# A change to a kernel

A Trainium2 kernel in raw Bass. Each change is traced through the code before it is run; then its result is given, and at the end why.

## The inputs

The reference program's inputs, by name, type and shape:

~~~text
x: float32 [64, 256, 256]
adj: int32 [64, 256, 256]
L0_gnn_W: float32 [256, 256]
L0_gnn_a: float32 [512, 1]
L0_ffn_W_in: float32 [256, 1160]
L0_ffn_conv_w: float32 [640, 4]
L0_ffn_conv_b: float32 [640]
L0_ffn_dt_bias: float32 [8]
L0_ffn_A_log: float32 [8]
L0_ffn_D: float32 [8]
L0_ffn_norm_w: float32 [512]
L0_ffn_W_out: float32 [512, 256]
L0_ffn_W_lin: float32 [256, 256]
L0_ffn_b_lin: float32 [256]
L1_gnn_adj: float32 [1]
L1_gnn_weight: float32 [4, 256, 256]
L1_gnn_bias: float32 [256]
L1_ffn_gate_w: float32 [256, 8]
L1_ffn_gate_b: float32 [8]
L1_ffn_w1: float32 [8, 256, 1024]
L1_ffn_b1: float32 [8, 1024]
L1_ffn_w2: float32 [8, 1024, 256]
L1_ffn_b2: float32 [8, 256]
~~~

## The kernel

This version passes the check below. Parts that the changes do not touch are left out, as marked.

~~~python
from contextlib import ExitStack
import concourse.bass as bass
from concourse import mybir
ALU = mybir.AluOpType
ACT = mybir.ActivationFunctionType
F32 = mybir.dt.float32
BF16 = mybir.dt.bfloat16
I32 = mybir.dt.int32
F32R = mybir.dt.float32r
AX = mybir.AxisListType
P = 128
EPS = 1e-5
# ... lines 13 to 15 left out
def need(eng, sem, n):
    if isinstance(n, int) and n <= 0:
        return
    eng.wait_ge(sem, n)
class Chain:
    def __init__(self, sem, per):
        self.sem, self.per, self.n = sem, per, 0
    def start(self):
        self.n = 0
    def link(self, eng, ins, b, carrier=None):
# ... lines 26 to 33 left out
def graph_mamba_moe(nc, io, out):
    x_d, xt_d, adj_d, adjt_d = io["x"], io["xT"], io["adj"], io["adjT"]
    NB, N, D = x_d.shape
    T = N // P
    DK = D // P
    DIN = io["L0_ffn_W_out"].shape[0]
    H = io["L0_ffn_D"].shape[0]
    HD = DIN // H
    XB = DIN // P
    CONVC = io["L0_ffn_conv_w"].shape[0]
    TAPS = io["L0_ffn_conv_w"].shape[1]
    NS = (CONVC - DIN) // 2
    CB = CONVC // P
    R = io["L1_gnn_weight"].shape[0]
    E = io["L1_ffn_gate_w"].shape[1]
# ... lines 49 to 53 left out
    TG = 2
    GROUP = TG * P
# ... lines 56 to 60 left out
    GT = GB * T
# ... lines 62 to 68 stand in the diff
    TRI = N + P
    ctx = ExitStack()
    with ctx:
        ctx.enter_context(nc.allow_non_contiguous_dma(reason="a few small vectors, one value to a partition"))
        def sb(name, shape, dt=F32):
# ... lines 74 to 80 stand in the diff
        identb = sb("identb", [P, P], BF16)
# ... lines 82 to 91 left out
        ones_row = sb("ones_row", [P, N])
# ... lines 93 to 101 stand in the diff
        conv_w = sb("conv_w", [P, CB, TAPS])
        conv_b = sb("conv_b", [P, CB])
        dt_b = sb("dt_b", [P, 1])
        a_log = sb("a_log", [P, 1])
# ... lines 106 to 116 stand in the diff
        lim = sb("lim", [P, GT, E])
        base = sb("base", [P, E])
        tokf = sb("tokf", [P, GT])
        ids_init = sb("ids_init", [P, (SLOTS + SPARE) // P], I32)
        tile_no = sb("tile_no", [P, TILES])
        part_no = sb("part_no", [P, 1])
# ... lines 123 to 142 stand in the diff
        bT, cT = sb("bT", [NS, N]), sb("cT", [NS, N])
# ... lines 144 to 151 left out
        junk = decay[:, :, :].rearrange("p h n -> p (h n)")[:, 0:2 * DK * D].rearrange(
# ... lines 153 to 159 stand in the diff
        masks = sb("masks", [P, T, R, N], F32R)
        hT = sb("hT", [P, DK, R * N])
# ... lines 162 to 168 stand in the diff
        cum, cumo, limo = (sb(n_, [P, GT, E]) for n_ in ("cum", "cumo", "limo"))
        lmax, gsum, grec, gmax, rmax, prb, slot1, lm, kept, tr1, df, kd = (
            sb(n_, [P, GT]) for n_ in
            ("lmax", "gsum", "grec", "gmax", "rmax", "prb", "slot1", "lm", "kept", "tr1", "df", "kd"))
# ... lines 173 to 179 stand in the diff
        b1 = [a[:, DK * FF:WUP] for a in w_up]
        w2 = [a[:, 0:FB * D].rearrange("p (f d) -> p f d", f=FB) for a in w_dn]
        b2 = [a[:, FB * D:WDN] for a in w_dn]
        load, over = sb("load", [P, E]), sb("over", [P, E, TE])
        filled, ends, gaps, skip = (sb(n_, [P, E]) for n_ in ("filled", "ends", "gaps", "skip"))
        skips, rowf, rowi = sb("skips", [P, 1]), sb("rowf", [P, 1]), sb("rowi", [P, 1], I32)
        past = decay[:, :, :].rearrange("p h n -> p (h n)")[:, FB * GROUP:FB * GROUP + TILES * E].rearrange(
# ... lines 187 to 193 stand in the diff
        xgn = xdt[:, 0, :].rearrange("p (j d) -> p j d", d=D)
        xgT = zs[:, 0:DK, :]
        yo = [hT[:, i, 0:TG * D].rearrange("p (j d) -> p j d", d=D) for i in range(2)]
# ... lines 197 to 203 left out
        gat_in, mix_in, out_in, rel_in = map(sem, ("gat_in", "mix_in", "out_in", "rel_in"))
# ... lines 205 to 210 stand in the diff
        ch1, ch1b, ch2, ch3, ch4, chr_ = (Chain(sem(n_), k_) for n_, k_ in
                                     (("dve_gat", 5), ("dve_gat_norm", 2), ("dve_mamba", 5), ("dve_rel", 2),
                                      ("dve_row", 2), ("dve_route", 12)))
        w_sum_made, w_gc_ready, xt_in, noedge_ready, wh_made, wh_ready, s12_ready, s2_made, z_ready = map(
            sem, ("w_sum_made", "w_gc_ready", "xt_in", "noedge_ready", "wh_made", "wh_ready", "s12_ready", "s2_made", "z_ready"))
        e_ready, prob_ready, prob_turned, probT_ready, hp_made, x1_ready, xn1_ready, xn1_turned, xn1T_ready = map(
            sem, ("e_ready", "prob_ready", "prob_turned", "probT_ready", "hp_made", "x1_ready", "xn1_ready",
                  "xn1_turned", "xn1T_ready"))
        x1b_ready, proj_made, tap_ready, conv_ready, dt_act, dt_ready, cs_ready, zs_ready, bc_ready, xs_ready = map(
            sem, ("x1b_ready", "proj_made", "tap_ready", "conv_ready", "dt_act", "dt_ready", "cs_ready", "zs_ready",
                  "bc_ready", "xs_ready"))
        g_made, g_ready, x_turned, xdt_ready, expo_made, decay_ready, m_ready, y_made = map(
            sem, ("g_made", "g_ready", "x_turned", "xdt_ready", "expo_made", "decay_ready",
                  "m_ready", "y_made"))
        yd_ready, yz_ready, y2_ready, y2h_ready, y2s_ready, out_made, x2_ready = map(
            sem, ("yd_ready", "yz_ready", "y2_ready", "y2h_ready", "y2s_ready", "out_made", "x2_ready"))
# ... lines 227 to 235 stand in the diff
        dn_in = [sem(f"dn_in{i}") for i in range(2)]
        gath = [sem(f"gath{i}") for i in range(RING)]
        put = [sem(f"put{i}") for i in range(2)]
        owner_ready, w_row_ready, rowi_ready, idr_in, idr_ready, ids_turned, ids_ready = map(
            sem, ("owner_ready", "w_row_ready", "rowi_ready", "idr_in", "idr_ready", "ids_turned", "ids_ready"))
        xgn_ready, xg_turned, xgT_ready, up_made, hid_ready, down_made, sum_ready, yo_ready = map(
            sem, ("xgn_ready", "xg_turned", "xgT_ready", "up_made", "hid_ready", "down_made", "sum_ready", "yo_ready"))
        che, chp = Chain(sem("dve_expert"), 5), Chain(sem("dve_plan"), 10)
        def by_tile(a):
            return a.rearrange("(t p) d -> p t d", p=P)
        def col(a):
            return a.rearrange("(h o) -> h o", o=1)
# ... lines 248 to 254 stand in the diff
            (w_in, by_tile(io["L0_ffn_W_in"])),
            (w_dt, by_tile(io["dt_w"])),
            (dt_b, col(io["dt_bias"])),
            (a_log, col(io["A_log"])),
            (conv_w, by_tile(io["L0_ffn_conv_w"])),
# ... lines 260 to 275 stand in the diff
            for dst, src in pairs:
                eng.dma_start(dst[:] if not isinstance(dst, bass.AP) else dst, src).then_inc(done, 16)
        def is_first(b):
            return isinstance(b, int) and b == 0
        x_v = x_d.rearrange("b (t p) d -> b p t d", p=P)
# ... lines 281 to 283 left out
        rows_v = rows_d.rearrange("(b t p) d -> b p t d", t=T, p=P)
        prk_v = rows_d.rearrange("(g t p) d -> g p t d", t=GT, p=P)
        prk_t = rows_d.rearrange("(t p) d -> p t d", p=P)
# ... lines 287 to 311 left out
        def routed(g):
            return GT * g if not isinstance(g, int) else min(GT * g, NT // P if g == GROUPS else NT // P - T)
# ... lines 314 to 324 left out
        def _(sp):
            load_all(sp, gat_loads, gat_in)
            def step(b1_, b2_, b3_, turn_):
                if b1_ is not None:
                    need(sp, noedge_ready, b1_)
                    sp.dma_start(adj[:], adj_v[b1_]).then_inc(adj_in, 16)
# ... lines 331 to 333 left out
                if b2_ is not None:
                    need(sp, masks_ready, b2_)
                    sp.dma_start(adjt[:], adjt_v[b2_]).then_inc(adjt_in, 16)
                if b3_ is not None:
# ... lines 338 to 351 stand in the diff
        def _(pool):
# ... lines 353 to 394 left out
            def step(b1_, b2_, b3_, turn_):
                if b1_ is not None:
                    rsqrt(0, b1_)
                if turn_ is not None:
                    g_, i, n = turn_
                    if not (isinstance(g_, int) and g_ == 0):
                        share = {GROUPS - 2: [GT], GROUPS - 1: [GT - T]}.get(g_, [T, T]) if isinstance(g_, int) else [T, T]
                        if share[i]:
                            place(g_ - 1, sum(share[:i]), sum(share[:i + 1]))
                if b3_ is not None:
                    pool.wait_ge(part_v, b3_ + 1)
# ... lines 406 to 411 stand in the diff
                    pool.wait_ge(x1_ready, b2_ + 1)
# ... lines 413 to 505 left out
        def _(act):
            def copy(dst, src):
                return nc.scalar.activation(dst, src, ACT.Copy)
            def tap(c, b):
                src = bank[6][:, 0:N] if c == XB else bank[3 + c // 2][:, (c % 2) * N:(c % 2 + 1) * N]
                return nc.scalar.activation(conv[:, c, :], src, ACT.Identity, bias=conv_b[:, c:c + 1],
                                            scale=conv_w[:, c, TAPS - 1:TAPS])
            act.dma_start(xT[:], xt_v[0]).then_inc(xt_in, 16)
            def h_part(i, b):
                d, c = i // 2, i % 2
                need(act, gy_made, b)
                act.wait_ge(h_made, 4 * b + i + 1)
# ... lines 518 to 524 stand in the diff
                    if is_first(b2_):
                        act.wait_ge(mix_in, 16 * len(mix_loads))
# ... lines 527 to 532 left out
                    nc.scalar.activation(dt_exp[:], dt_abs[:], ACT.Exp, scale=-1.0).then_inc(dt_act, 1)
# ... lines 534 to 551 left out
                if b1_ is not None:
                    act.wait_ge(rstd_ready[0], b1_ + 1)
                    act.wait_ge(wh_made, b1_ + 1)
# ... lines 555 to 561 stand in the diff
                    h_part(2, b3_)
# ... lines 563 to 568 left out
                if b2_ is not None:
# ... lines 570 to 575 left out
                    nc.scalar.activation(xs[:], conv[:, 0:XB, :], ACT.Silu).then_inc(xs_ready, 1)
                    act.wait_ge(proj_made, 5 * b2_ + 5)
                    nc.scalar.activation(zs[:, 2:4, :], bank[2][:, :], ACT.Silu).then_inc(zs_ready, 1)
                if b1_ is not None:
                    act.wait_ge(s2_made, b1_ + 1)
                    need(act, e_ready, b1_)
                    for t in range(T):
# ... lines 583 to 590 stand in the diff
                    act.wait_ge(g_made, b2_ + 1)
                    need(act, m_ready, 4 * b2_)
                    copy(g[:], bank[5][:, 0:TRI + T * H]).then_inc(g_ready, 1)
                if b1_ is not None:
# ... lines 595 to 602 left out
                    copy(probT[:], bank[0][:, :]).then_inc(probT_ready, 1)
                if b2_ is not None:
                    for h in range(H):
                        act.wait_ge(expo_made, 8 * b2_ + h + 1)
# ... lines 607 to 615 stand in the diff
                        act.wait_ge(proj_made, 5 * b2_ + 5)
                    copy(xn1T[:], bank[5][:, :]).then_inc(xn1T_ready, 1)
# ... lines 618 to 623 left out
                if turn_ is not None and turn_[1] == turn_[2] - 1:
                    g_, i, n = turn_
# ... lines 626 to 646 left out
        def _(dve):
# ... lines 648 to 664 left out
            for u in range(H // 4):
# ... lines 666 to 686 stand in the diff
                chain.link(dve, ins, b)
                v.tensor_scalar(ve[i][:], mv[i][:, :, 1], EPS, None, ALU.add).then_inc(var_ready[i], 1)
# ... lines 689 to 695 stand in the diff
                src = bank[6][:, 0:N] if c == XB else bank[3 + c // 2][:, (c % 2) * N:(c % 2 + 1) * N]
                first = {XB: 0, 0: 3, 1: 6, 2: 9, 3: 12}[c]
                for k in range(1, TAPS):
                    v.scalar_tensor_tensor(conv[:, c, k:N], src[:, 0:N - k], conv_w[:, c, TAPS - 1 - k:TAPS - k],
                                           conv[:, c, k:N], ALU.mult, ALU.add).then_inc(conv_ready, 1)
# ... lines 701 to 746 left out
            def step(b1_, b2_, b3_, turn_):
# ... lines 748 to 762 left out
                if b2_ is not None:
# ... lines 764 to 766 left out
                        taps(c, b2_)
# ... lines 768 to 774 stand in the diff
                        dve.wait_ge(a_ready, 1)
# ... lines 776 to 788 left out
                if b1_ is not None:
# ... lines 790 to 799 left out
                    v.tensor_scalar(nmax[:], emax[:], -1.0, None, ALU.mult).then_inc(e_ready, 1)
                if is_first(b1_):
                    dve.wait_ge(out_in, 16 * len(out_loads))
                    for c in range(XB):
                        ins = v.tensor_scalar(w_out[:, c, :], w_out[:, c, :], norm_w[:, c:c + 1], None, ALU.mult)
                    ins.then_inc(w_out_scaled, 1)
                if b2_ is not None:
                    dve.wait_ge(g_ready, b2_ + 1)
                    need(dve, y_made, 2 * b2_)
# ... lines 809 to 815 left out
                if b3_ is not None:
                    dve.wait_ge(gy_made, b3_ + 1)
# ... lines 818 to 825 stand in the diff
                if b2_ is not None:
                    weigh(range(2, 4), b2_)
                if b1_ is not None:
                    dve.wait_ge(prob_ready, b1_ + 1)
                    ch1.link(dve, v.reciprocal(rsum[:], esum[:]), b1_)
                    if is_first(b1_):
                        dve.wait_ge(w_out_turned, 1)
# ... lines 833 to 850 stand in the diff
                if b2_ is not None:
                    for u in range(2):
# ... lines 853 to 855 left out
                        for j in (2 * u, 2 * u + 1):
                            ins = v.scalar_tensor_tensor(y[:, j, :], xs[:, j, :], d_col[:, j:j + 1],
                                                         bank[2 + u][:, (j % 2) * N:(j % 2 + 1) * N], ALU.mult,
                                                         ALU.add)
                        ins.then_inc(yd_ready, 1)
                        dve.wait_ge(yd_ready, 2 * b2_ + 1 + u)
# ... lines 862 to 874 stand in the diff
                if b2_ is not None:
                    dve.wait_ge(out_made, b2_ + 1)
                    v.tensor_scalar(ve[4][:], bank[5][:, 0:T], 1.0 / DIN, EPS, ALU.mult, ALU.add).then_inc(var_ready[4], 1)
                    dve.wait_ge(rstd_ready[4], b2_ + 1)
                    dve.wait_ge(x1b_ready, b2_ + 1)
# ... lines 880 to 886 stand in the diff
                    deviation(2, x2, ch3, b2_)
            rounds(dve, step)
            lk = lambda ins: chp.link(dve, ins, 0)
            dve.wait_ge(base_ready, GROUPS)
# ... lines 891 to 909 left out
            v.tensor_copy(idr_f, idr).then_inc(idr_ready, 1)
# ... lines 911 to 914 left out
            def normalise_group(n, q, lap):
                dve.wait_ge(gath[q], 16 * TG * (lap + 1))
# ... lines 917 to 923 stand in the diff
# ... lines 924 to 933 left out
# ... lines 934 to 940 stand in the diff
                che.link(dve, v.tensor_tensor(isnan, yo[i], yo[i], ALU.not_equal), n, carry)
# ... lines 942 to 944 left out
                v.tensor_tensor(yo[i], yo[i], xg[q][:, :, 0:D], ALU.add).then_inc(yo_ready, 1)
# ... lines 946 to 948 left out
        def _(pe):
            mm, turn = nc.tensor.matmul, nc.tensor.transpose
# ... lines 951 to 958 stand in the diff
                        ins = turn(dst[:, k * N + t * P:k * N + (t + 1) * P], src[:, t, k * P:(k + 1) * P], identf[:])
                return ins
            def project(dst, first):
                for k in range(DK):
                    ins = mm(dst, w_in[:, k, first:first + P], xn1T[:, k, :], start=k == 0, stop=k == DK - 1)
                return ins
# ... lines 965 to 972 stand in the diff
                             stop=k == DK - 1)
                return ins
# ... lines 975 to 981 stand in the diff
# ... lines 982 to 1006 left out
            def step(b1_, b2_, b3_, turn_):
                if b2_ is not None:
                    if is_first(b2_):
                        pe.wait_ge(mix_in, 16 * len(mix_loads))
# ... lines 1011 to 1017 stand in the diff
# ... lines 1018 to 1030 left out
                if is_first(b2_):
                    pe.wait_ge(conv_ready, 3)
                    pe.wait_ge(dt_act, 1)
                    pe.wait_ge(w_outT_ready, 1)
# ... lines 1035 to 1041 stand in the diff
                    attend(0, 0)
                    attend(1, 0).then_inc(wh_made, 1)
                if b3_ is not None:
                    if is_first(b3_):
                        pe.wait_ge(rel_in, 16 * len(rel_loads))
# ... lines 1047 to 1050 left out
                    pe.wait_ge(masks_ready, b3_ + 1)
# ... lines 1052 to 1058 stand in the diff
                            for part in range(2):
# ... lines 1060 to 1080 left out
                if b2_ is not None:
# ... lines 1082 to 1091 left out
                    for t in range(T):
                        for c in range(XB):
# ... lines 1094 to 1099 stand in the diff
                    pe.wait_ge(wh_ready, b1_ + 1)
# ... lines 1101 to 1105 left out
                if is_first(b1_):
                    pe.wait_ge(w_out_scaled, 1)
                    for k in range(DK):
# ... lines 1109 to 1114 stand in the diff
                    relate(1, range(2, R)).then_inc(gy_made, 1)
                if b2_ is not None:
                    expo(range(4, H), b2_)
                if b1_ is not None:
                    pe.wait_ge(probT_ready, b1_ + 1)
# ... lines 1120 to 1126 stand in the diff
                    pe.wait_ge(decay_ready, 8 * b2_ + 8)
                    for j in range(XB):
# ... lines 1129 to 1135 left out
                        if j % 2:
# ... lines 1137 to 1165 stand in the diff
                    if b1_ is not None:
# ... lines 1167 to 1171 left out
                if turn_ is not None and turn_[1] == turn_[2] - 1:
                    g_, i, n = turn_
# ... lines 1174 to 1224 left out
INPUTS = ['x', 'adj', 'L0_gnn_W', 'L0_gnn_a', 'L0_ffn_W_in', 'L0_ffn_conv_w', 'L0_ffn_conv_b', 'L0_ffn_dt_bias',
# ... lines 1226 to 1232 left out
def kernel(**inputs):
# ... lines 1234 to 1237 left out
    arrays, io = {}, {}
    given = {name: np.ascontiguousarray(inputs[name]) for name in INPUTS}
    given["adjT"] = np.ascontiguousarray(given["adj"].transpose(0, 2, 1))
    copies = P // given["L0_ffn_A_log"].shape[0]
    given["dt_bias"] = np.tile(given.pop("L0_ffn_dt_bias"), copies)
# ... lines 1243 to 1248 stand in the diff
    given["moe_dn"] = by_partition(w2, np.repeat(b2[:, None, :], P, axis=1))
    for name, a in given.items():
        arrays[f"in_{name}"] = a
        io[name] = nc.dram_tensor(f"in_{name}", a.shape, mybir.dt.from_np(a.dtype), kind="ExternalInput").ap()
# ... lines 1253 to 1259 left out
~~~

## The check

Each version is built for the chip and then run in the instruction-level simulator with its race detector on. The run must end, and the outputs must be finite and agree with the reference within bounds. A version can fail by a data race, a semaphore race, a deadlock, NaN or inf, wrong values, a read of memory that it has not written, or a refusal by the build. The simulator fills memory that was never written with NaN and refuses most reads of bytes that still belong to an earlier tile.

## Change 1, to the kernel above

~~~diff
--- before.py
+++ after.py
@@ -62,7 +62,8 @@
     GROUPS = NB // GB + 1
     WUP = D // P * FF + FB
     WDN = FB * D + D
-    ROW = D + 4
+    GX = D + E
+    ROW = GX + 4
     assert T == 2 and DK == 2 and XB == 4 and CB == XB + 1 and H == 2 * XB and 2 * NS == P
     assert R == 4 and E == 8 and CAP % GROUP == 0 and NT % GROUP == 0 and D % P == 0 and TILES <= P and NB % GB == 0 and NB >= 3 * GB
     EXPO = (2, 5, 3, 4)
@@ -74,7 +75,9 @@
             return ctx.enter_context(nc.sbuf_tensor(name, shape, dt))
         def sem(name):
             return ctx.enter_context(nc.semaphore(name))
-        bank = [ctx.enter_context(nc.psum_tensor(f"bank{i}", [P, 512], F32)) for i in range(8)]
+        bank = [ctx.enter_context(nc.psum_tensor(f"bank{i}", [P, 512], F32)) for i in range(6)]
+        bank67 = ctx.enter_context(nc.psum_tensor("bank67", [P, 2, 512], F32))
+        bank += [bank67[:, i, :] for i in range(2)]
         rows_d = nc.dram_tensor("token_rows", [NT, ROW], F32, kind="Internal").ap()
         ids_d = nc.dram_tensor("slot_ids", [SLOTS + SPARE + NT, 1], I32, kind="Internal").ap()
         identf = sb("identf", [P, P])
@@ -93,9 +96,9 @@
         mhalf = sb("mhalf", [P, T])
         BEATS = 384
         beats = sb("beats", [P, BEATS])
-        w_gat = sb("w_gat", [P, DK, D])
+        w_gat = sb("w_gat", [P, DK, GX])
         a_bc = sb("a_bc", [P, 2, D])
-        WS = D + 2
+        WS = GX + 2 + E
         w_gc = sb("w_gc", [P, DK, WS])
         w_in = sb("w_in", [P, DK, 2 * DIN + 2 * NS + H])
         w_dt = sb("w_dt", [P, DK, P])
@@ -106,11 +109,12 @@
         a_neg = sb("a_neg", [P, 2])
         d_col = sb("d_col", [P, XB])
         norm_w = sb("norm_w", [P, XB])
-        w_lin = sb("w_lin", [P, DK, D])
-        w_proj = sb("w_proj", [P, XB, D])
-        b_lin = sb("b_lin", [P, D])
-        w_rel = sb("w_rel", [P, R, DK, D])
-        b_rel = sb("b_rel", [P, D])
+        w_lin = sb("w_lin", [P, DK, GX])
+        w_proj = sb("w_proj", [P, XB, GX])
+        b_lin = sb("b_lin", [P, GX])
+        w_rel = sb("w_rel", [P, R, DK, GX])
+        b_rel = sb("b_rel", [P, GX])
+        b_cols = sb("b_cols", [P, 2, DK])
         gate_w = sb("gate_w", [P, DK, E])
         gate_b = sb("gate_b", [P, T, E])
         rev = sb("rev", [P, GT, E])
@@ -123,20 +127,20 @@
         steps = sb("steps", [P, TE])
         def pair(name, dt=F32, n=D):
             return sb(name, [P, 2, n], dt)
-        x = pair("x_sb")
+        x = pair("x_sb", F32, GX)
         adj = pair("adj_sb", I32, N)
         adjt = pair("adjt_sb", I32, N)
         noedge = pair("noedge", F32, N)
-        xT, wh = pair("xT_sb", F32, N), pair("wh")
+        xT, wh = pair("xT_sb", F32, N), pair("wh", F32, GX)
         z, e, prob, probT = pair("z", F32, N), pair("e", F32, N), pair("prob", F32, N), pair("probT", F32, N)
         s12 = sb("s12", [P, T, 2])
         emax, nmax, esum, rsum = sb("emax", [P, T]), sb("nmax", [P, T]), sb("esum", [P, T]), sb("rsum", [P, T])
-        x1, xn1, xn1T = pair("x1"), pair("xn1"), pair("xn1T", F32, N)
+        x1, xn1, xn1T = pair("x1", F32, GX), pair("xn1"), pair("xn1T", F32, N)
         stats = [sb(f"stats{i}", [P, T, 6]) for i in range(4)]
         mv = [sb(f"mv{i}", [P, T, 2]) for i in range(4)]
         ve = [sb(f"ve{i}", [P, T]) for i in range(5)]
         rstd = [sb(f"rstd{i}", [P, T]) for i in range(5)]
-        x1b = pair("x1b")
+        x1b = pair("x1b", F32, GX)
         conv = sb("conv", [P, CB, N])
         xs = sb("xs", [P, XB, N])
         zs = sb("zs", [P, XB, N])
@@ -153,7 +157,7 @@
             "p (i k d) -> p i k d", i=2, k=DK)
         y, y2 = sb("y", [P, XB, N]), sb("y2", [P, XB, N])
         y2h, y2s = sb("y2h", [P, 2, N]), sb("y2s", [P, N])
-        x2, x2b = pair("x2"), pair("x2b")
+        x2, x2b = pair("x2", F32, GX), pair("x2b", F32, GX)
         xn2 = pair("xn2")
         xp = [pair(f"xp{i}", F32R) for i in range(2)]
         xp_hi = xp[0][:].bitcast(F32)
@@ -162,7 +166,6 @@
         w_out = hT[:, 0, :].rearrange("p (c d) -> p c d", c=XB)
         w_outT = hT[:, 1, :].rearrange("p (k c) -> p k c", k=DK)
         row = sb("row", [P, T, ROW])
-        xn3, xn3T = pair("xn3"), pair("xn3T", F32, N)
         lg, lg2, ge, eq, rv = (sb(n_, [P, GT, E]) for n_ in ("lg", "lg2", "ge", "eq", "rv"))
         oh = sb("oh", [P, GT, E])
         ohb = sb("ohb", [P, GT, E], BF16)
@@ -173,7 +176,7 @@
         prk = sb("prk", [P, GT, 2])
         slot = sb("slot", [P, GT], I32)
         tid = sb("tid", [P, GT], I32)
-        mv[3], rstd[3] = row[:, :, D:D + 2], row[:, :, D + 1]
+        mv[3], rstd[3] = row[:, :, GX:GX + 2], row[:, :, GX + 1]
         w_up = [sb(f"w_up_{i}", [P, WUP]) for i in range(2)]
         w_dn = [sb(f"w_dn_{i}", [P, WDN]) for i in range(2)]
         w1 = [a[:, 0:DK * FF].rearrange("p (k f) -> p k f", k=DK) for a in w_up]
@@ -187,7 +190,11 @@
             "p (t e) -> p t e", e=E)
         owner = sb("owner", [P, TILES])
         w_row = sb("w_row", [P, TILES], I32)
-        idr, idr_f = x2b[:, 0, :].bitcast(I32), x2b[:, 1, :]
+        idr, idr_f = x2b[:, 0, 0:GROUP].bitcast(I32), x2b[:, 1, 0:GROUP]
+        gwc = w_gc[:, :, GX + 2:WS]
+        w_gatT, w_linT = (w_dn[1][:, i * DK * D:(i + 1) * DK * D].rearrange("p (k o) -> p k o", k=DK) for i in range(2))
+        w_relT = w_up[1][:, 0:R * DK * D].rearrange("p (r k o) -> p r k o", r=R, k=DK)
+        REL, PROJ = 320, 384
         ids, idc = sb("ids", [P, TG, P], I32), sb("idc", [P, TG, P], I32)
         ring = w_in[:, :, :].rearrange("p k n -> p (k n)")
         xg = [ring[:, i * TG * ROW:(i + 1) * TG * ROW].rearrange("p (j d) -> p j d", d=ROW) for i in range(RING)]
@@ -205,6 +212,9 @@
         built, rows_named, built_v, a_exp, a_ready = map(sem, ("built", "rows_named", "built_v", "a_exp", "a_ready"))
         w_out_scaled, w_out_turned, w_outT_ready, w_proj_made, w_proj_ready = map(
             sem, ("w_out_scaled", "w_out_turned", "w_outT_ready", "w_proj_made", "w_proj_ready"))
+        gate_sum_made, gwc_ready, gat_more_made, gat_more_ready, more_sum_made, lin_more_made, lin_more_ready = map(
+            sem, ("gate_sum_made", "gwc_ready", "gat_more_made", "gat_more_ready", "more_sum_made", "lin_more_made",
+                  "lin_more_ready"))
         x_in, adj_in, adjt_in = map(sem, ("x_in", "adj_in", "adjt_in"))
         var_ready = [sem(f"var_ready{i}") for i in range(5)]
         rstd_ready = [sem(f"rstd_ready{i}") for i in range(5)]
@@ -227,9 +237,8 @@
         x2b_ready, masks_ready, xn2_ready, part_a, part_v, h_made, hT_ready, gy_made, x3_ready = map(
             sem, ("x2b_ready", "masks_ready", "xn2_ready", "part_a", "part_v", "h_made", "hT_ready",
                   "gy_made", "x3_ready"))
-        xn3_ready, xn3_turned, xn3T_ready, gate_made, lg_in, lg_ready, ge_ready, oh_ready, cum_made, base_ready = map(
-            sem, ("xn3_ready", "xn3_turned", "xn3T_ready", "gate_made", "lg_in", "lg_ready", "ge_ready", "oh_ready", "cum_made",
-                  "base_ready"))
+        lg_in, lg_ready, ge_ready, oh_ready, cum_made, base_ready = map(
+            sem, ("lg_in", "lg_ready", "ge_ready", "oh_ready", "cum_made", "base_ready"))
         prk_ready, slot_ready, rows_out, prk_out, x3_out, ids_set, ids_out = map(
             sem, ("prk_ready", "slot_ready", "rows_out", "prk_out", "x3_out", "ids_set", "ids_out"))
         up_in = [sem(f"up_in{i}") for i in range(2)]
@@ -248,7 +257,9 @@
         gb = io["L1_ffn_gate_b"].partition_broadcast(P)
         d_pair = io["L0_ffn_D"].rearrange("(j two) -> two j", two=2)
         gat_loads = [
-            (w_gat, by_tile(io["L0_gnn_W"])),
+            (gate_w, by_tile(io["L1_ffn_gate_w"])),
+            (w_gat[:, :, 0:D], by_tile(io["L0_gnn_W"])),
+            (w_gatT, by_tile(io["gnn_WT"])),
             (a_bc, io["L0_gnn_a"].rearrange("(a d) o -> (a o) d", a=2).partition_broadcast(P)),
         ]
         mix_loads = [
@@ -260,16 +271,21 @@
             (conv_b, io["L0_ffn_conv_b"].rearrange("(c p) -> p c", p=P)),
         ]
         mix_loads += [(d_col[HD * i:HD * (i + 1), :], d_pair[i].partition_broadcast(HD)) for i in range(2)]
-        mix_loads += [(b_lin, io["L0_ffn_b_lin"].partition_broadcast(P))]
+        mix_loads += [(b_lin[:, 0:D], io["L0_ffn_b_lin"].partition_broadcast(P))]
         out_loads = [
             (w_out, by_tile(io["L0_ffn_W_out"])),
             (norm_w, io["L0_ffn_norm_w"].rearrange("(c p) -> p c", p=P)),
-            (w_lin, by_tile(io["L0_ffn_W_lin"])),
+            (w_lin[:, :, 0:D], by_tile(io["L0_ffn_W_lin"])),
+            (w_linT, by_tile(io["lin_WT"])),
+            (b_cols[:, 0, :], io["L0_ffn_b_lin"].rearrange("(k p) -> p k", p=P)),
+            (b_cols[:, 1, :], io["L1_gnn_bias"].rearrange("(k p) -> p k", p=P)),
         ]
         rel_loads = [
-            (w_rel, io["L1_gnn_weight"].rearrange("r (k p) o -> p r k o", p=P)),
-            (b_rel, io["L1_gnn_bias"].partition_broadcast(P)),
-            (gate_w, by_tile(io["L1_ffn_gate_w"])),
+            (w_rel[:, r, :, 0:D], by_tile(io["L1_gnn_weight"][r])) for r in range(R)
+        ]
+        rel_loads += [
+            (b_rel[:, 0:D], io["L1_gnn_bias"].partition_broadcast(P)),
+            (w_relT, io["rel_WT"].rearrange("r (k p) o -> p r k o", p=P)),
         ]
         rel_loads += [(gate_b[:, t, :], gb) for t in range(T)]
         def load_all(eng, pairs, done):
@@ -338,14 +354,14 @@
                     sp.wait_ge(x3_ready, b3_ + 1)
                     sp.dma_start(x3_v[b3_], row[:, :, 0:D]).then_inc(x3_out, 16)
                     sp.wait_ge(rstd_ready[3], b3_ + 1)
-                    sp.dma_start(rows_v[b3_][:, :, 0:D + 2], row[:, :, 0:D + 2]).then_inc(rows_out, 16)
+                    sp.dma_start(rows_v[b3_][:, :, 0:GX + 2], row[:, :, 0:GX + 2]).then_inc(rows_out, 16)
                     g_, i, n = turn_
                     if i == n - 1:
                         sp.wait_ge(prk_ready, g_ + 1)
                         if isinstance(g_, int):
-                            to = prk_t[:, routed(g_):routed(g_ + 1), D + 2:ROW]
+                            to = prk_t[:, routed(g_):routed(g_ + 1), GX + 2:ROW]
                         else:
-                            to = prk_v[g_][:, :, D + 2:ROW]
+                            to = prk_v[g_][:, :, GX + 2:ROW]
                         sp.dma_start(to, prk[:, 0:n * T, :]).then_inc(prk_out, 16)
             rounds(sp, step)
         @block.gpsimd
@@ -406,6 +422,7 @@
                 if b2_ is not None:
                     if is_first(b2_):
                         pool.wait_ge(ids_set, 16)
+                        pool.wait_ge(lin_more_ready, 1)
                         pool.wait_ge(mix_in, 16 * len(mix_loads))
                         pool.dma_start(w_up[0][:], io["moe_up"][0:P, :]).then_inc(up_in[0], 16)
                         pool.dma_start(w_dn[0][:], io["moe_dn"][0:P, :]).then_inc(dn_in[0], 16)
@@ -518,7 +535,7 @@
                 copy(hT[:, d, 512 * c:512 * (c + 1)], bank[6 + c][:, :]).then_inc(hT_ready, 1)
             def step(b1_, b2_, b3_, turn_):
                 if b1_ is not None:
-                    act.dma_start(x[:], x_v[b1_]).then_inc(x_in, 16)
+                    act.dma_start(x[:, :, 0:D], x_v[b1_]).then_inc(x_in, 16)
                 if is_first(b1_):
                     load_all(act, out_loads, out_in)
                 if b2_ is not None:
@@ -555,7 +572,7 @@
                     if not is_last(b1_):
                         act.dma_start(xT[:], xt_v[b1_ + 1]).then_inc(xt_in, 16)
                     for t in range(T):
-                        ins = nc.scalar.activation(s12[:, t, :], bank[t][:, D:WS], ACT.Copy, scale=rstd[0][:, t:t + 1])
+                        ins = nc.scalar.activation(s12[:, t, :], bank[t][:, GX:GX + 2], ACT.Copy, scale=rstd[0][:, t:t + 1])
                     ins.then_inc(s12_ready, 1)
                 if b3_ is not None:
                     h_part(1, b3_)
@@ -583,8 +600,10 @@
                         ins = nc.scalar.activation(z[:, t, :], bank[7][:, 0:N], ACT.Identity, bias=s12[:, t, 0:1])
                     ins.then_inc(z_ready, 1)
                     need(act, hp_made, b1_)
-                    for t in range(T):
-                        ins = nc.scalar.activation(wh[:, t, :], bank[t][:, 0:D], ACT.Copy, scale=rstd[0][:, t:t + 1])
+                    need(act, x1_ready, b1_)
+                    for t in range(T):
+                        copy(x[:, t, D:GX], bank[t][:, GX + 2:WS])
+                        ins = nc.scalar.activation(wh[:, t, :], bank[t][:, 0:GX], ACT.Copy, scale=rstd[0][:, t:t + 1])
                     ins.then_inc(wh_ready, 1)
                 nc.scalar.preload_act_table(ACT.Exp)
                 if b2_ is not None:
@@ -607,9 +626,6 @@
                         if h == 0:
                             need(act, y_made, 2 * b2_)
                         nc.scalar.activation(decay[:, h, :], bank[EXPO[h % 4]][:, 0:TRI], ACT.Exp).then_inc(decay_ready, 1)
-                if b3_ is not None:
-                    act.wait_ge(xn3_turned, b3_ + 1)
-                    copy(xn3T[:], bank[7][:, :]).then_inc(xn3T_ready, 1)
                 if b1_ is not None:
                     act.wait_ge(xn1_turned, b1_ + 1)
                     if b2_ is not None:
@@ -666,21 +682,34 @@
                 v.tensor_scalar(sel[:, u, :], ones_row[:, 0:P], mine[:, u:u + 1], None, ALU.mult)
                 v.tensor_scalar(selneg[:, u, :], ones_row[:], mine_neg[:, u:u + 1], None, ALU.mult)
             dve.wait_ge(gat_in, 16 * len(gat_loads))
+            dve.wait_ge(gate_sum_made, 1)
+            for k in range(DK):
+                ins = v.scalar_tensor_tensor(w_gc[:, k, GX + 2:WS], bank[6][:, 0:E], -1.0 / D, gate_w[:, k, :], ALU.mult,
+                                             ALU.add)
+            ins.then_inc(gwc_ready, 1)
             dve.wait_ge(w_sum_made, 1)
             for k in range(DK):
-                ins = v.scalar_tensor_tensor(w_gc[:, k, 0:D], bank[4][:, 0:D], -1.0 / D, w_gat[:, k, :], ALU.mult,
+                ins = v.scalar_tensor_tensor(w_gc[:, k, 0:D], bank[4][:, 0:D], -1.0 / D, w_gat[:, k, 0:D], ALU.mult,
                                              ALU.add)
             ins.then_inc(built_v, 1)
+            dve.wait_ge(gat_more_made, 1)
+            v.tensor_copy(w_gat[:, :, D:GX], bank[6][:, E:(1 + DK) * E].rearrange("p (k e) -> p k e", k=DK)).then_inc(
+                gat_more_ready, 1)
             dve.wait_ge(built_v, 1)
             carry(dve)
             for i in range(2):
                 for k in range(DK):
-                    ins = v.tensor_tensor_reduce(junk[:, i, k, :], w_gc[:, k, 0:D], a_bc[:, i, :], 1.0, 0.0, ALU.mult,
-                                                 ALU.add, w_gc[:, k, D + i:D + i + 1])
+                    v.tensor_tensor_reduce(junk[:, i, k, :], w_gc[:, k, 0:D], a_bc[:, i, :], 1.0, 0.0, ALU.mult,
+                                           ALU.add, w_gc[:, k, GX + i:GX + i + 1])
+            dve.wait_ge(gat_more_ready, 1)
+            dve.wait_ge(more_sum_made, 1)
+            for k in range(DK):
+                ins = v.scalar_tensor_tensor(w_gc[:, k, D:GX], bank[4][:, D:GX], -1.0 / D, w_gat[:, k, D:GX], ALU.mult,
+                                             ALU.add)
             ins.then_inc(w_gc_ready, 1)
             def deviation(i, src, chain, b):
                 for t in range(T):
-                    ins = v.bn_stats(stats[i][:, t, :], src[:, t, :])
+                    ins = v.bn_stats(stats[i][:, t, :], src[:, t, 0:D])
                 chain.link(dve, ins, b, carry)
                 for t in range(T):
                     ins = v.bn_aggr(mv[i][:, t, :], stats[i][:, t, :])
@@ -689,7 +718,7 @@
             def normalise(i, dst, src, done, b):
                 dve.wait_ge(rstd_ready[i], b + 1)
                 for t in range(T):
-                    ins = v.tensor_scalar(dst[:, t, :], src[:, t, :], mv[i][:, t, 0:1], rstd[i][:, t:t + 1],
+                    ins = v.tensor_scalar(dst[:, t, :], src[:, t, 0:D], mv[i][:, t, 0:1], rstd[i][:, t:t + 1],
                                           ALU.subtract, ALU.mult)
                 ins.then_inc(done, 1)
             def taps(c, b):
@@ -768,7 +797,11 @@
                     if is_first(b2_):
                         dve.wait_ge(w_proj_made, 1)
                         for k in range(2):
-                            ins = v.tensor_copy(w_proj[:, 2 * k:2 * k + 2, :], bank[6 + k][:, :])
+                            ins = v.tensor_copy(w_proj[:, 2 * k:2 * k + 2, 0:D], bank[6 + k].rearrange("p (c d) -> p c d", d=D))
+                        v.tensor_copy(w_rel[:, :, :, D:GX], bank[0][:, REL:REL + R * DK * E].rearrange(
+                            "p (r k e) -> p r k e", r=R, k=DK))
+                        ins = v.tensor_copy(w_proj[:, :, D:GX], bank[0][:, PROJ:PROJ + XB * E].rearrange(
+                            "p (c e) -> p c e", c=XB))
                         ins.then_inc(w_proj_ready, 1)
                         dve.wait_ge(a_exp, 1)
                         v.tensor_scalar(a_neg[:, 1:2], a_neg[:, 0:1], -1.0, None, ALU.mult).then_inc(a_ready, 1)
@@ -818,8 +851,7 @@
                     dve.wait_ge(x2b_ready, b3_ + 1)
                     need(dve, x3_out, 16 * b3_)
                     need(dve, rows_out, 16 * b3_)
-                    ins = v.tensor_tensor(row[:, :, 0:D], bank[6][:, :].rearrange("p (t d) -> p t d", t=T), x2b[:],
-                                          ALU.add)
+                    ins = v.tensor_tensor(row[:, :, 0:GX], bank67[:, :, 0:GX], x2b[:], ALU.add)
                     ins.then_inc(x3_ready, 1)
                     dve.wait_ge(x3_ready, b3_ + 1)
                     deviation(3, row[:, :, 0:D], ch4, b3_)
@@ -833,18 +865,27 @@
                         for k in range(DK):
                             ins = v.tensor_copy(w_outT[:, k, :], bank[2 + k][:, :])
                         ins.then_inc(w_outT_ready, 1)
+                        dve.wait_ge(lin_more_made, 1)
+                        v.tensor_copy(w_lin[:, :, D:GX], bank[6][:, 3 * E:5 * E].rearrange("p (k e) -> p k e", k=DK))
+                        v.tensor_copy(b_lin[:, D:GX], bank[6][:, 5 * E:6 * E])
+                        v.tensor_copy(b_rel[:, D:GX], bank[6][:, 6 * E:7 * E]).then_inc(lin_more_ready, 1)
                     dve.wait_ge(hp_made, b1_ + 1)
                     if b2_ is not None:
                         dve.wait_ge(x1b_ready, b2_ + 1)
                     for t in range(T):
-                        ins = v.scalar_tensor_tensor(x1[:, t, :], bank[1][:, t * D:(t + 1) * D], rsum[:, t:t + 1],
+                        ins = v.scalar_tensor_tensor(x1[:, t, :], bank[t][:, 0:GX], rsum[:, t:t + 1],
                                                      x[:, t, :], ALU.mult, ALU.add)
                     ins.then_inc(x1_ready, 1)
                     dve.wait_ge(x1_ready, b1_ + 1)
                     deviation(1, x1, ch1b, b1_)
                 if b3_ is not None:
-                    need(dve, xn3_turned, b3_)
-                    normalise(3, xn3, row[:, :, 0:D], xn3_ready, b3_)
+                    if is_first(b3_):
+                        dve.wait_ge(rel_in, 16 * len(rel_loads))
+                    dve.wait_ge(rstd_ready[3], b3_ + 1)
+                    for t in range(T):
+                        ins = v.scalar_tensor_tensor(lg[:, T * turn_[1] + t, :], row[:, t, D:GX], row[:, t, GX + 1:GX + 2],
+                                                     gate_b[:, t, :], ALU.mult, ALU.add)
+                    ins.then_inc(lg_in, 1)
                 if b1_ is not None:
                     need(dve, xn1_turned, b1_)
                     normalise(1, xn1, x1, xn1_ready, b1_)
@@ -862,13 +903,7 @@
                         v.tensor_tensor(y[:, 2 * u:2 * u + 2, :], y[:, 2 * u:2 * u + 2, :], zs[:, 2 * u:2 * u + 2, :],
                                         ALU.mult).then_inc(yz_ready, 1)
                 if b3_ is not None:
-                    if is_first(b3_):
-                        dve.wait_ge(rel_in, 16 * len(rel_loads))
-                    dve.wait_ge(gate_made, b3_ + 1)
                     g_, i, n = turn_
-                    ins = v.tensor_tensor(lg[:, T * i:T * (i + 1), :], bank[6][:, 0:T * E].rearrange("p (t e) -> p t e", t=T),
-                                          gate_b[:], ALU.add)
-                    ins.then_inc(lg_in, 1)
                     if i == n - 1:
                         dve.wait_ge(lg_in, b3_ + 1)
                         route(g_, n * T)
@@ -880,7 +915,7 @@
                     if b3_ is not None:
                         dve.wait_ge(x2b_ready, b3_ + 1)
                     for t in range(T):
-                        ins = v.scalar_tensor_tensor(x2[:, t, :], bank[4][:, t * D:(t + 1) * D], rstd[4][:, t:t + 1],
+                        ins = v.scalar_tensor_tensor(x2[:, t, :], bank[(4, 2)[t]][:, 0:GX], rstd[4][:, t:t + 1],
                                                      x1b[:, t, :], ALU.mult, ALU.add)
                     ins.then_inc(x2_ready, 1)
                     dve.wait_ge(x2_ready, b2_ + 1)
@@ -917,7 +952,7 @@
                 if not (isinstance(n, int) and n == 0):
                     dve.wait_ge(xg_turned, DK * n)
                 for j in range(TG):
-                    ins = v.tensor_scalar(xgn[:, j, :], xg[q][:, j, 0:D], xg[q][:, j, D:D + 1], xg[q][:, j, D + 1:D + 2],
+                    ins = v.tensor_scalar(xgn[:, j, :], xg[q][:, j, 0:D], xg[q][:, j, GX:GX + 1], xg[q][:, j, GX + 1:GX + 2],
                                           ALU.subtract, ALU.mult)
                 ins.then_inc(xgn_ready, 1)
             def body(n, q, half, lap):
@@ -934,7 +969,7 @@
                 lk = lambda ins: che.link(dve, ins, n)
                 che.start()
                 for j in range(TG):
-                    ins = v.tensor_scalar(yo[i][:, j, :], yo[i][:, j, :], xg[q][:, j, D + 2:D + 3], None, ALU.mult)
+                    ins = v.tensor_scalar(yo[i][:, j, :], yo[i][:, j, :], xg[q][:, j, GX + 2:GX + 3], None, ALU.mult)
                 lk(ins)
                 v.tensor_scalar(isp, yo[i], float("inf"), None, ALU.is_equal)
                 v.tensor_scalar(isn, yo[i], float("-inf"), None, ALU.is_equal)
@@ -951,8 +986,21 @@
             pe.wait_ge(built, 2)
             pe.wait_ge(gat_in, 16 * len(gat_loads))
             for k in range(DK):
-                ins = mm(bank[4][:, 0:D], ones_row[:, 0:P], w_gat[:, k, :], start=k == 0, stop=k == DK - 1)
+                ins = mm(bank[6][:, 0:E], ones_row[:, 0:P], gate_w[:, k, :], start=k == 0, stop=k == DK - 1)
+            ins.then_inc(gate_sum_made, 1)
+            for k in range(DK):
+                ins = mm(bank[4][:, 0:D], ones_row[:, 0:P], w_gat[:, k, 0:D], start=k == 0, stop=k == DK - 1)
             ins.then_inc(w_sum_made, 1)
+            pe.wait_ge(gwc_ready, 1)
+            for i in range(DK):
+                for k in range(DK):
+                    ins = mm(bank[6][:, (1 + i) * E:(2 + i) * E], w_gatT[:, k, i * P:(i + 1) * P], gwc[:, k, :],
+                             start=k == 0, stop=k == DK - 1)
+            ins.then_inc(gat_more_made, 1)
+            pe.wait_ge(gat_more_ready, 1)
+            for k in range(DK):
+                ins = mm(bank[4][:, D:GX], ones_row[:, 0:P], w_gat[:, k, D:GX], start=k == 0, stop=k == DK - 1)
+            ins.then_inc(more_sum_made, 1)
             def turn_pair(dst, src):
                 for k in range(DK):
                     for t in range(T):
@@ -965,8 +1013,6 @@
             def attend(t, b):
                 if t == 0:
                     pe.wait_ge(xt_in, 16 * (b + 1))
-                    need(pe, probT_ready, b)
-                else:
                     need(pe, x1_ready, b)
                 for k in range(DK):
                     ins = mm(bank[t][:, 0:WS], xT[:, k, t * P:(t + 1) * P], w_gc[:, k, :], start=k == 0,
@@ -975,7 +1021,7 @@
             def relate(t, relations):
                 for r in relations:
                     for d in range(DK):
-                        ins = mm(bank[6][:, t * D:(t + 1) * D], hT[:, d, r * N + t * P:r * N + (t + 1) * P],
+                        ins = mm(bank[6 + t][:, 0:GX], hT[:, d, r * N + t * P:r * N + (t + 1) * P],
                                  w_rel[:, r, d, :], start=r == 0 and d == 0, stop=r == R - 1 and d == DK - 1)
                 return ins
             def expo(heads, b):
@@ -1011,7 +1057,7 @@
                     pe.wait_ge(xn1T_ready, b2_ + 1)
                     need(pe, yd_ready, 2 * b2_)
                     if b3_ is not None:
-                        need(pe, lg_in, b3_)
+                        need(pe, x3_ready, b3_)
                     project(bank[6][:, 0:N], DIN + DIN)
                     for k in range(DK):
                         ins = mm(bank[6][:, N:2 * N], w_dt[:, k, :], xn1T[:, k, :], start=k == 0, stop=k == DK - 1)
@@ -1035,7 +1081,19 @@
                     for c in range(XB):
                         for k in range(DK):
                             ins = mm(bank[6 + c // 2][:, (c % 2) * D:(c % 2 + 1) * D],
-                                     w_outT[:, k, c * P:(c + 1) * P], w_lin[:, k, :], start=k == 0, stop=k == DK - 1)
+                                     w_outT[:, k, c * P:(c + 1) * P], w_lin[:, k, 0:D], start=k == 0, stop=k == DK - 1)
+                    pe.wait_ge(lin_more_ready, 1)
+                    for c in range(XB):
+                        for k in range(DK):
+                            mm(bank[0][:, PROJ + c * E:PROJ + (c + 1) * E], w_outT[:, k, c * P:(c + 1) * P],
+                               w_lin[:, k, D:GX], start=k == 0, stop=k == DK - 1)
+                    pe.wait_ge(rel_in, 16 * len(rel_loads))
+                    for r in range(R):
+                        for i in range(DK):
+                            for k in range(DK):
+                                j = REL + (r * DK + i) * E
+                                ins = mm(bank[0][:, j:j + E], w_relT[:, r, k, i * P:(i + 1) * P], gwc[:, k, :],
+                                         start=k == 0, stop=k == DK - 1)
                     ins.then_inc(w_proj_made, 1)
                 if is_first(b1_):
                     pe.wait_ge(w_gc_ready, 1)
@@ -1052,7 +1110,7 @@
                     for d in range(DK):
                         for c in range(2):
                             if d == 0:
-                                need(pe, lg_in, b3_)
+                                need(pe, x3_ready, b3_)
                                 need(pe, base_ready, turn_[0])
                             else:
                                 pe.wait_ge(hT_ready, 4 * b3_ + c + 1)
@@ -1094,6 +1152,8 @@
                             ins = turn(bank[3 + t][:, c * P:(c + 1) * P], xs[:, c, t * P:(t + 1) * P], identf[:])
                         ins.then_inc(x_turned, 1)
                 if b3_ is not None:
+                    if b1_ is not None:
+                        pe.wait_ge(z_ready, b1_ + 1)
                     relate(1, range(0, 2))
                 if b1_ is not None:
                     pe.wait_ge(prob_ready, b1_ + 1)
@@ -1109,6 +1169,15 @@
                         for c in range(XB):
                             ins = turn(bank[2 + k][:, c * P:(c + 1) * P], w_out[:, c, k * P:(k + 1) * P], identf[:])
                     ins.then_inc(w_out_turned, 1)
+                    for i in range(DK):
+                        for k in range(DK):
+                            mm(bank[6][:, (3 + i) * E:(4 + i) * E], w_linT[:, k, i * P:(i + 1) * P], gwc[:, k, :],
+                               start=k == 0, stop=k == DK - 1)
+                    for i in range(2):
+                        for k in range(DK):
+                            ins = mm(bank[6][:, (5 + i) * E:(6 + i) * E], b_cols[:, i, k:k + 1].broadcast_to([P, P]),
+                                     gwc[:, k, :], start=k == 0, stop=k == DK - 1)
+                    ins.then_inc(lin_more_made, 1)
                 if b2_ is not None:
                     expo(range(0, 4), b2_)
                 if b3_ is not None:
@@ -1120,7 +1189,7 @@
                     pe.wait_ge(wh_ready, b1_ + 1)
                     for t in range(T):
                         for k in range(T):
-                            ins = mm(bank[1][:, t * D:(t + 1) * D], probT[:, k, t * P:(t + 1) * P], wh[:, k, :],
+                            ins = mm(bank[t][:, 0:GX], probT[:, k, t * P:(t + 1) * P], wh[:, k, :],
                                      start=k == 0, stop=k == T - 1)
                     ins.then_inc(hp_made, 1)
                 if b2_ is not None:
@@ -1137,29 +1206,17 @@
                             ins.then_inc(y_made, 1)
                 if b1_ is not None and not is_last(b1_):
                     attend(0, b1_ + 1)
-                if b3_ is not None:
-                    pe.wait_ge(xn3_ready, b3_ + 1)
-                    if b1_ is not None:
-                        pe.wait_ge(z_ready, b1_ + 1)
-                    turn_pair(bank[7], xn3).then_inc(xn3_turned, 1)
                 if b1_ is not None and not is_last(b1_):
                     attend(1, b1_ + 1).then_inc(wh_made, 1)
                 if b1_ is not None:
                     pe.wait_ge(xn1_ready, b1_ + 1)
                     turn_pair(bank[5], xn1).then_inc(xn1_turned, 1)
-                if b3_ is not None:
-                    pe.wait_ge(xn3T_ready, b3_ + 1)
-                    for u in range(T):
-                        for k in range(DK):
-                            ins = mm(bank[6][:, u * E:(u + 1) * E], xn3T[:, k, u * P:(u + 1) * P],
-                                     gate_w[:, k, :], start=k == 0, stop=k == DK - 1)
-                    ins.then_inc(gate_made, 1)
                 for t in range(T):
                     if b2_ is not None:
                         for j in range(XB):
                             if t == 0 and j % 2 == 0:
                                 pe.wait_ge(yz_ready, 2 * b2_ + 1 + j // 2)
-                            ins = mm(bank[4][:, t * D:(t + 1) * D], y[:, j, t * P:(t + 1) * P], w_proj[:, j, :],
+                            ins = mm(bank[(4, 2)[t]][:, 0:GX], y[:, j, t * P:(t + 1) * P], w_proj[:, j, :],
                                      start=j == 0, stop=j == XB - 1)
                 if b2_ is not None:
                     pe.wait_ge(y2s_ready, b2_ + 1)
@@ -1243,6 +1300,9 @@
     given["A_log"] = np.tile(given.pop("L0_ffn_A_log"), copies)
     given["dt_w"] = np.ascontiguousarray(np.tile(given["L0_ffn_W_in"][:, -P // copies:], (1, copies)))
     given["xT"] = np.ascontiguousarray(given["x"].transpose(0, 2, 1))
+    given["gnn_WT"] = np.ascontiguousarray(given["L0_gnn_W"].T)
+    given["lin_WT"] = np.ascontiguousarray(given["L0_ffn_W_lin"].T)
+    given["rel_WT"] = np.ascontiguousarray(given["L1_gnn_weight"].transpose(0, 2, 1))
     w1, b1, w2, b2 = (np.asarray(inputs[f"L1_ffn_{n}"]) for n in ("w1", "b1", "w2", "b2"))
     experts, f = b1.shape
     given["moe_up"] = by_partition(w1, b1.reshape(experts, f // P, P).transpose(0, 2, 1))
~~~

### Trace

1. Hunks in order, without judgement.
- Constants: GX = D + E = 264, ROW = 268, WS = 274.
- PSUM: banks 6 and 7 become views of one tensor `bank67` [P,2,512].
- SBUF: `w_gat, w_lin, w_proj, w_rel, b_lin, b_rel, x, wh, x1, x1b, x2, x2b` gain 8 columns. `b_cols` is new, and `xn3, xn3T` are removed.
- Overlays: `gwc` is the tail of `w_gc`, `w_gatT, w_linT` sit in `w_dn[1]`, and `w_relT` sits in `w_up[1]`.
- Semaphores: seven new setup ones; `xn3_*` and `gate_made` are removed.
- Loads: `gate_w` moves to the first list; three transposed weights and `b_cols` are added.
- SP: row columns move to GX. Pool: waits `lin_more_ready`.
- ACT: x load into 0:D, `s12` from GX, a copy into `x[:, t, D:GX]`, and the xn3T copy goes.
- DVE: setup products, copies from bank 0 columns 320 to 415, x3 over two banks, x1 from banks 0 and 1, x2 from banks 4 and 2, and lg from `row`.
- PE: the matching products, changed waits in `attend`, and `relate`, hp and output in new banks.
- Host: three transposed arrays.

2. Algebra. `gwc` is gate_w minus its column mean, so any row times `gwc` ignores the row's mean. Columns D:GX of `x` are x·gwc. Those of `w_gat` are W·gwc, centred again by `more_sum_made`. `w_lin`, `w_proj` and `w_rel` extend likewise, and both biases get b·gwc. Then `row[:, t, D:GX]` times rstd plus `gate_b` equals the old logits. The lhsT of W·gwc must hold W transposed, and `gnn_WT`, `lin_WT` and the per-relation transpose supply it. Values agree.

3. Setup order. PE writes bank 6 columns 0:8 and increments `gate_sum_made`; DVE reads them and increments `gwc_ready`. PE waits for that before columns 8:24, then `gat_more_made` leads to the DVE copy and `gat_more_ready`. PE then writes bank 4 columns 256:264. The earlier DVE read of bank 4 precedes that copy on the strict FIFO, and DVE itself waited `built_v`. DVE rereads `w_gat` after `dve.wait_ge(gat_more_ready, 1)`. No cycle: PE's `w_sum_made` product precedes its wait on `gwc_ready`.

4. Round 0. The lin products use `w_linT` and `b_cols` from `out_loads`. Does PE wait for those loads? `pe.wait_ge(w_out_scaled, 1)` follows DVE's `wait_ge(out_in, ...)`, whose count uses `len(out_loads)`. Bank 6 columns 24:56 are read before `lin_more_ready`. PE's next bank-6 write, `project(bank[6]...)`, waits xn1T_ready 1, and xn1 is made later on DVE. The stationary operand `b_cols[...].broadcast_to([P, P])` is step 0 in the free dimension; dim 0 still steps one row, which is the Trainium skill's SBUF rule for an operand's partitions.

5. Round 1, `w_proj`. PE waits `lin_more_ready` (done in round 0), writes bank 0 columns 384:416, then waits `rel_in` and writes 320:384. attend(0, 1) already left columns 0:274 there. Are they damaged? The Trainium skill's PSUM page says `start` clears bits, not data, and that group is closed, so the data stays. DVE reads 320:416 before `w_proj_ready`. PE's next bank-0 write, the prob transpose, waits `prob_ready`; that needs DVE's `e_ready`, later in DVE order than the copies. Bytes are ordered.

6. Same bank, other columns: can ACT's `s12` read of `bank[0][:, GX:GX + 2]` for b1 = 1 overlap PE's round-1 writes? ACT waits rstd_ready[0] 2 and wh_made 2. wh_made 2 came from the end of round 0. The printed lines show no edge from `w_proj_made` to ACT; the place of deviation(0) on DVE and ACT's lines 534 to 551 are left out. The PSUM page warns that two engines on one bank and quadrant collide even at disjoint columns. Had deviation(0) stood after DVE's `w_proj_made` wait, the read would be ordered. This stays open as a possible bank conflict.

7. Steady `attend`. Bank 0 and bank 1 now hold hp of batch b1, read by DVE for x1. attend(0, b1+1) needs x1_ready ≥ b1+1, so both reads are done. Can it deadlock? DVE reaches x1 after `hp_made`, issued by PE before this wait, and after `x1b_ready` for b2. Pool's x1b needs x1 of an earlier round, and `lin_more_ready` came in round 0. For b = 0 `need` returns at once.

8. `x[:, t, D:GX]`. ACT writes it after `need(act, x1_ready, b1_)`, so the last reader is finished. DVE reads it after hp_made, which follows PE's `wait_ge(wh_ready, ...)`, incremented by the last wh activation behind both copies on ACT's FIFO. The load and bn_stats use 0:D only, so nothing unwritten is read.

9. `relate`. t = 0 accumulates in bank 6, t = 1 in bank 7. Bank 7 also carries z in the same round. The new `pe.wait_ge(z_ready, b1_ + 1)` stands before relate(1, 0:2). It adds no cycle, because the next PE wait, `prob_ready`, already depends on z. Between the two halves of the t = 1 group the printed products go to banks 0, 2, 3, 4 and 5. `gy_made` then lets DVE read both banks with one PSUM tensor input, which is legal; multi-bank reads are allowed on trn2. The next round's bank 6 and 7 writes wait `x3_ready, b3_`.

10. Output product. t = 0 goes to bank 4, t = 1 to bank 2. Bank 2 held y for u = 0; PE waited yz_ready 2·b2+1 and +2 before t = 1, and yz follows yd, the bank-2 reader. Next round's bank-2 projection must follow x2. The printed `proj_made, 5 * b2_ + 5` makes bank 2 the fifth projection, behind bank 4's, which needed x2 before too. That wait is in left-out lines.

11. `row`, lg and ring. bn_aggr writes GX and GX+1, rstd overwrites GX+1, and the SP stores 0:GX+2. `dve.wait_ge(rstd_ready[3], ...)` precedes the lg read. `gate_b` is covered by the moved `rel_in` wait, and `lg_in` still gets one increment per b3. The expert phase reads GX, GX+1 and GX+2 consistently. One ring slot grows from 520 to 536 elements against 2320 (at DIN 512, NS 64, H 8); four slots take 2144. SBUF shrinks by 4096 bytes and gains less.

12. Overlay lifetime. Printed early Pool loads touch `w_up[0]` and `w_dn[0]` only, so the transposed weights in slot 1 survive until the expert phase. `b_rel` and `w_rel` extra columns are written in rounds 0 and 1, before b3 starts. The `idr` view keeps 256 contiguous elements per half.

13. Weighing. No deadlock, unwritten read or wrong value follows from any step. The one fault candidate is step 6, a disjoint-column bank overlap in round 1, which depends on unseen lines. The riskiest byte-level access is relate(1) in bank 7, closed by the new `z_ready` wait. The forecast leans to a pass, with a bank conflict as the main alternative.

Verdict before the run: it passes the check (chance of passing: 62 in 100).

### Result

The version failed with a data race.

~~~text
PsumBankConflict: PSUM bank conflict (core 0): PE WRITE(bank0) and the earlier Activation READ(bank0) both use PSUM bank 0, partitions 0-31, and nothing orders them: the earlier instruction is Activation instruction #33 and engine PE is only synchronized with Activation instructions through #26.
Prior Instruction I-2372 : ACT Activation out=[dt.float32@s12_set:[[4, 128], [1, 2]]] in=[dt.float32@bank0_set+264:[[512, 128], [1, 2]], 0, dt.float32@rstd0_set:[[2, 128], [1, 1]], 0] func=ActivationFunctionType.Copy 
Current Instruction I-6076 :  PE Matmult wait:S[lin_more_ready]>=1 out=[dt.float32@bank0_set+384:[[512, 128], [1, 8]]] in=[dt.float32@w_lin_set+256:[[528, 128], [1, 8]], dt.float32@hT_set+1024:[[2048, 128], [1, 128]]] start_tensor_calc=True stop_tensor_calc=False tile_size=(128, 128) tile_position=(0, 0) 
~~~

## Trying a fix

Step 6 found this: PE's I-6076 writes `bank0_set+384` while ACT's s12 read I-2372, at +264, is unordered (Activation #33, PE synchronized through #26). PE must wait for `s12_ready` 2, round 1's count, before its first extra bank-0 product; a wait for `wh_made` cannot supply that.

~~~diff
--- before.py
+++ after.py
@@ -1084,4 +1084,5 @@
                                      w_outT[:, k, c * P:(c + 1) * P], w_lin[:, k, 0:D], start=k == 0, stop=k == DK - 1)
                     pe.wait_ge(lin_more_ready, 1)
+                    pe.wait_ge(s12_ready, 2)
                     for c in range(XB):
                         for k in range(DK):
~~~

The second `s12_ready` increment comes from the t = 1 read, behind I-2372 on ACT's FIFO, so both reads precede PE's bank-0 products. ACT reached I-2372 before I-6076, so the new wait should close no cycle. The remaining risk is a hidden conflict between DVE's bank-0 copies and ACT's later `wh` read; bank 7, which carried both `w_proj` and z before, likely orders them through left-out lines. Chance of passing: 80 in 100.

The patched version passed the check.

The pass bears out that ordering `s12_ready` 2 before the bank-0 products closes the race and no cycle; nothing was run on a chip. It cures the fault, and through `w_proj_made` DVE's copies follow the reads too. PE gives up overlapping its later work with both reads. "PE must wait" is too strong: products in a bank free at that point would also do. The forecast's ordering of the `wh` read is guessed from left-out lines.

## Why change 1 failed

The rule is the Trainium skill's PSUM page: two engines must not access one bank and quadrant at once, even at different columns. Before the change, the printed products of this setup block went to banks 6 and 7 only, so they could not meet ACT's `s12` read in bank 0. On a chip an actual overlap raises `PSUM_COLLISION` and can corrupt the read, so the harm is real though dependent on timing.

The trace in hindsight. Step 6 found the exact pair, then left it "open as a possible bank conflict", and step 13 ranked it below a pass because it "depends on unseen lines". The printed code said more. ACT issues `nc.scalar.activation(dt_exp[:], dt_abs[:], ACT.Exp, scale=-1.0).then_inc(dt_act, 1)` before the `s12` loop, and PE enters the setup block on `pe.wait_ge(dt_act, 1)`. That increment proves nothing about the later read. `lin_more_ready` belongs to the previous round. `conv_ready` and `w_outT_ready` are raised by DVE, and no printed line makes DVE wait for that read before it raises them. Listing these waits beside ACT's order would have shown that no printed wait covers the read, which is ground for a higher weight on the race. PE's lines 1018 to 1030 are left out, so the printed code alone did not settle it.

Step 5 closed with "Bytes are ordered", which holds for bytes but is too weak a test for PSUM. It names the DVE copies out of bank 0 but does not ask whether they are ordered against ACT's read, which they had to be as well. In the patched version they are, because they wait for `w_proj_made`, which PE's products raise after the new wait.

Step 3 cites DVE's `built_v` wait for the order on bank 4, but that wait stands after the copy that raises `gat_more_ready`. It adds nothing there, and only DVE's queue order supports the step.

Step 11's "four slots" was unsupported, since the value of `RING` is not printed.

To carry over. When a change puts extra products into free columns of a PSUM bank, list every other engine's access to the same quadrants of that bank that could run at the same time, in this round or a neighbouring one, and find the wait or chain of waits that orders each. An increment issued earlier on that engine's queue does not cover an access issued after it.
